# A change to a kernel

A Trainium2 kernel in Tile for eight cores. Each change is traced through the code before it is run; then its result is given, and at the end why.

## The inputs

From the reference program:

~~~python
kernel_name = 'mk_seq_postln_d2_jaxref_r8_17c5dd'
~~~

The reference program's inputs, by name, type and shape, before any split over the cores:

~~~text
L0_attn_x: bfloat16 [4, 512, 128]
L0_attn_Wq: bfloat16 [128, 128]
L0_attn_bq: bfloat16 [128]
L0_attn_Wk: bfloat16 [128, 32]
L0_attn_bk: bfloat16 [32]
L0_attn_Wv: bfloat16 [128, 32]
L0_attn_bv: bfloat16 [32]
L0_attn_ln_g: bfloat16 [128]
L0_attn_ln_b: bfloat16 [128]
L0_attn_Wo: bfloat16 [128, 128]
L0_attn_bo: bfloat16 [128]
L0_ffn_gate_w: bfloat16 [8, 128]
L0_ffn_w1: bfloat16 [8, 128, 704]
L0_ffn_w2: bfloat16 [8, 704, 128]
L0_ffn_w3: bfloat16 [8, 128, 704]
L1_attn_Wq: bfloat16 [128, 64]
L1_attn_Wk: bfloat16 [128, 64]
L1_attn_Wv: bfloat16 [128, 128]
L1_ffn_W1: bfloat16 [128, 512]
L1_ffn_b1: bfloat16 [512]
L1_ffn_quantum_phases: bfloat16 [512]
L1_ffn_quantum_weights_real: bfloat16 [512]
L1_ffn_quantum_weights_imag: bfloat16 [512]
L1_ffn_W2: bfloat16 [512, 128]
L1_ffn_b2: bfloat16 [128]
~~~

## The kernel

This version passes the check below. Lines that stand in the diff are not repeated here, as marked.

~~~python
import math
from concourse import bass, mybir
from concourse.libnrt import ArmIdentity, get_dma_mask_from_physical
ACT = mybir.ActivationFunctionType
ALU = mybir.AluOpType
AX = mybir.AxisListType.X
BF = mybir.dt.bfloat16
FH = mybir.dt.float16
F32 = mybir.dt.float32
I32 = mybir.dt.int32
# ... lines 11 to 16 stand in the diff
    return {"L0_attn_x": (("core_a", "core_b"), None, None)}
def _physical():
    table = {}
    for k in range(128):
        a = ArmIdentity(k, n=128)
        table[a.logical] = a.pa
    return table
def _mask(src, dst):
    return get_dma_mask_from_physical(src.phys, dst.phys)
def kernel(tc, ins, outs):
    nc = tc.nc
    out = outs[0]
    ins = {k: a[tuple(slice(None) for _ in a.shape)] for k, a in ins.items()}
    pas = _physical()
    x = ins["L0_attn_x"][0]
    v, g, s, pe = nc.vector, nc.gpsimd, nc.scalar, nc.tensor
    with (
        tc.tile_pool(name="const", bufs=1) as cp,
        tc.tile_pool(name="work", bufs=1) as wp,
        tc.tile_pool(name="rot", bufs=3) as rp,
        tc.tile_pool(name="psS", bufs=2, space=PSUM) as psS,
        tc.tile_pool(name="psO", bufs=2, space=PSUM) as psO,
        tc.tile_pool(name="psM", bufs=2, space=PSUM) as psM,
    ):
        def big(dt=F32):
            n = 1024 if dt == F32 else 2048
            return psS.tile([128, n], dt, tag="S", name="S")
        def mid(dt=F32):
            n = 512 if dt == F32 else 1024
            return psM.tile([128, n], dt, tag="M", name="M")
        xt = cp.tile([128, 4, 128], BF, name="xt")
        nc.sync.dma_start(out=xt[:], in_=x.rearrange("(p j) d -> p j d", j=4))
        wq = cp.tile([128, 128], BF, name="wq")
# ... lines 50 to 64 stand in the diff
        nc.sync.dma_start(out=lng[:], in_=ins["L0_attn_ln_g"].unsqueeze(1))
        lnb = cp.tile([128, 1], BF, name="lnb")
# ... lines 67 to 93 stand in the diff
                nc.sync.dma_start(out=w2m[r0:r0 + 64, 2 * i + half, :], in_=w2rows[k * 128 + r0:k * 128 + r0 + 64, :])
        wq1 = cp.tile([128, 64], BF, name="wq1")
        nc.sync.dma_start(out=wq1[:], in_=ins["L1_attn_Wq"][:, :])
        wk1 = cp.tile([128, 64], BF, name="wk1")
        nc.sync.dma_start(out=wk1[:], in_=ins["L1_attn_Wk"][:, :])
        wv1 = cp.tile([128, 128], BF, name="wv1")
# ... lines 100 to 201 stand in the diff
            pe.matmul(fp[:, 128:256], lhsT=lnbB[:], rhs=wo[:], start=True, stop=False)
# ... lines 203 to 212 stand in the diff
            sp = big()
            spv = sp[:].rearrange("p (g c) -> p g c", g=2)
            for gi in range(2):
                gg = 2 * gp + gi
                pe.matmul(
                    spv[:, gi, 0:4 * w].rearrange("p (h q) -> p h q", h=4),
                    lhsT=kT[32 * gg:32 * gg + 32, kb * 128:(kb + 1) * 128],
# ... lines 220 to 251 stand in the diff
        def transpose_to(dst, src):
            tp = mid(FH)
            pe.transpose(tp[:, 0:128], src, idh[:])
            v.tensor_copy(dst, tp[:, 0:128])
        def post_attn(t):
            rc = rp.tile([128, 16], F32, tag="rc", name="rc")
            v.reciprocal(rc[:], ovw[t][:, :, 8])
            o = rp.tile([128, 128], FH, tag="o", name="o")
            v.tensor_tensor(
# ... lines 261 to 276 stand in the diff
            v.memset(lg[:, 4:8], -3.0e38)
            v.tensor_copy(lg[:, 0:4], lp[:, 0:4])
            m8 = rp.tile([128, 8], F32, tag="m8", name="m8")
            v.max(m8[:], lg[:])
# ... lines 281 to 286 stand in the diff
            v.tensor_tensor(d[:, 2:3], d[:, 2:3], d[:, 3:4], ALU.subtract)
            c2 = rp.tile([128, 4], F32, tag="c2", name="c2")
            v.tensor_scalar(c2[:], lg[:, 0:4], m8[:, 1:2], d[:, 3:4], ALU.is_ge, ALU.mult)
            v.tensor_scalar(cw[:, t, :], lg[:, 0:4], m8[:, 0:1], d[:, 2:3], ALU.is_ge, ALU.mult)
            v.tensor_tensor(cw[:, t, :], cw[:, t, :], c2[:], ALU.add)
# ... lines 292 to 313 stand in the diff
                for e in range(e0, e1 + 1):
                    rhs = w2[:, k, :] if e0 == e1 else w2m[:, e, :]
                    pe.matmul(
# ... lines 317 to 372 stand in the diff
            s1, s2 = cc.sems
            for arm in tc.SwitchCoreId([ENG.Pool], n=128):
                peer = pas[arm.logical ^ 1]
                mk = _mask(arm.pa, peer)
                cc.remote_dma(x2R[:], x2T[:], remote_sem=s1, pid=peer.pnc, routing_id=peer.rid, dma_engine_mask=mk)
                cc.wait_inc(s1, mk.bit_count(), acquire=[x2R[:]])
            blocks = [(x2T, 0), (x2R, 0), (x2T, 1), (x2R, 1)]
            q1p = mid()
            pe.matmul(q1p[0:64, 0:256], lhsT=wq1[:], rhs=x2T[:].rearrange("d t q -> d (t q)"), start=True, stop=True)
            q1 = wp.tile([64, 256], FH, name="q1")
            v.tensor_copy(q1[:], q1p[0:64, 0:256])
# ... lines 384 to 389 stand in the diff
                s.activation(k1[:, o, :, :], kp1[0:64, 0:256].rearrange("d (t q) -> d t q", t=2), ACT.Copy)
                vp1 = mid()
                for t in range(2):
                    pe.matmul(vp1[:, t * 128:(t + 1) * 128], lhsT=src[:, t, :], rhs=wv1[:], start=True, stop=True)
                v.tensor_copy(v1[:, o::2, 0:128], vp1[:, 0:256].rearrange("p (t d) -> p t d", t=2))
            p1 = wp.tile([128, 2, 2, 256], BF, name="p1")
            for t in range(2):
                sp = big()
                w = 256 - 128 * t
                for o in range(2):
                    pe.matmul(sp[:, o * 512:o * 512 + w], lhsT=k1[:, o, t, :], rhs=q1[:, t * 128:256], start=True, stop=True)
                s.activation(
                    p1[:, t, :, 0:w], sp[:].rearrange("p (o c) -> p o c", o=2)[:, :, 0:w], ACT.Exp, scale=0.125)
                v.tensor_tensor(p1[:, t, 0, 0:128], p1[:, t, 0, 0:128], tri[:, 0:128], ALU.mult)
                v.tensor_tensor(p1[:, t, 1, 0:128], p1[:, t, 1, 0:128], omask[:], ALU.mult)
            x3 = wp.tile([128, 2, 128], FH, name="x3")
            x3T = wp.tile([128, 2, 128], FH, name="x3T")
            for t in range(2):
                o1 = psO.tile([128, 512], F32, tag="O", name="O")
                n = 0
                for kt in range(t + 1):
                    for o in range(2):
                        pe.matmul(
                            o1[:, 0:129], lhsT=p1[:, kt, o, (t - kt) * 128:(t - kt) * 128 + 128], rhs=v1[:, 2 * kt + o, 0:129],
                            start=n == 0, stop=n == 2 * t + 1,
                        )
                        n += 1
                rc = rp.tile([128, 1], F32, tag="rc1", name="rc1")
# ... lines 418 to 425 stand in the diff
            cyc = cp.tile([128, 2, 4], F32, name="cyc")
            ncy = cp.tile([128, 2, 4], I32, name="ncy")
            sc = cp.tile([128, 2, 4], F32, name="sc")
            I2P = 1.0 / (2 * math.pi)
            TWO_PI = 2 * math.pi * (1 - 1e-6)
            v.tensor_scalar(cyc[:, 0, :], th, I2P, None, ALU.mult)
            v.tensor_scalar(cyc[:, 1, :], th, I2P, 0.25, ALU.mult, ALU.add)
            v.tensor_copy(ncy[:], cyc[:])
            v.tensor_tensor(cyc[:], cyc[:], ncy[:], ALU.subtract)
            s.activation(sc[:], cyc[:], ACT.Sin, scale=TWO_PI)
            amp = cp.tile([128, 4], F32, name="amp")
            v.tensor_tensor(amp[:], sc[:, 1, :], wre, ALU.mult)
            am2 = cp.tile([128, 4], F32, name="am2")
            v.tensor_tensor(am2[:], sc[:, 0, :], wim, ALU.mult)
            v.tensor_tensor(amp[:], amp[:], am2[:], ALU.add)
            v.scalar_tensor_tensor(amp[:], amp[:], 0.1, wim, ALU.mult, ALU.mult)
            thc = cp.tile([128, 4], F32, name="thc")
            v.scalar_tensor_tensor(thc[:], b1f, 0.1 * I2P, cyc[:, 0, :], ALU.mult, ALU.add)
            thr = cp.tile([128, 4], F32, name="thr")
            v.tensor_scalar(thr[:], thc[:], TWO_PI, None, ALU.mult)
            act = wp.tile([128, 4, 2, 128], FH, name="act")
            for t in range(2):
                hp = mid()
                for k in range(4):
                    pe.matmul(hp[:, k * 128:(k + 1) * 128], lhsT=fw1[:, k * 128:(k + 1) * 128], rhs=x3T[:, t, :], start=True, stop=True)
                n = rp.tile([128, 4, 128], I32, tag="ni", name="ni")
                w = rp.tile([128, 4, 128], F32, tag="wr", name="wr")
                sn = rp.tile([128, 4, 128], BF, tag="sn", name="sn")
                u = rp.tile([128, 4, 128], FH, tag="u", name="u")
                hv = hp[:, 0:512].rearrange("p (k q) -> p k q", k=4)
                for k in range(4):
                    v.tensor_scalar(n[:, k, :], hv[:, k, :], 0.1 * I2P, thc[:, k:k + 1], ALU.mult, ALU.add)
                v.scalar_tensor_tensor(w[:], hv, 0.1 * I2P, n[:], ALU.mult, ALU.subtract)
                for k in range(4):
                    s.activation(sn[:, k, :], w[:, k, :], ACT.Sin, scale=TWO_PI, bias=thr[:, k:k + 1])
                for k in range(4):
                    v.scalar_tensor_tensor(u[:, k, :], sn[:, k, :], amp[:, k:k + 1], hv[:, k, :], ALU.mult, ALU.add)
                    v.tensor_scalar(act[:, k, t, :], u[:, k, :], b1f[:, k:k + 1], 0.0, ALU.add, ALU.max)
                yp = psO.tile([128, 512], F32, tag="O", name="O")
                pe.matmul(yp[:, 0:128], lhsT=ones[0:1, 0:128], rhs=fb2[:], start=True, stop=False)
                for k in range(4):
# ... lines 467 to 473 stand in the diff
                if r:
                    for t in range(2):
                        cc.remote_dma(
                            fin[:, r // 2, t, r % 2, :], fin[:, 0, t, 0, :], remote_sem=s2,
                            pid=root.pnc, routing_id=root.rid, dma_engine_mask=_mask(arm.pa, root),
                        )
                else:
                    total = sum(2 * _mask(pas[arm.logical + q], root).bit_count() for q in range(1, 8))
                    cc.wait_inc(s2, total, acquire=[fin[:]])
        with tc.If(nc.sync.partition_id() == 0):
            for b in range(4):
                nc.sync.dma_start(
                    out=out[b].rearrange("(t p c) d -> p t (c d)", t=2, c=2),
                    in_=fin[:, b].rearrange("p t c d -> p t (c d)"),
                )
~~~

## The check

Each version is built for the chip and then run in the instruction-level simulator with its race detector on. The run must end, and the outputs must be finite and agree with the reference within bounds. A version can fail by a data race, a semaphore race, a deadlock, NaN or inf, wrong values, a read of memory that it has not written, or a refusal by the build. The simulator fills memory that was never written with NaN and refuses most reads of bytes that still belong to an earlier tile. Tile gives a tile its slot at its first write; tiles of one tag take their slots in the order in which the code first writes them, while other ready work may be reordered; a deadlock over slots is found when the kernel is built. The race detector takes semaphore waits and drains, with what follows from them, as order. Queue order serves between TensorE's matmuls and transposes, except in the row-tile case below; on another engine it does not order a compute instruction's write after an earlier compute instruction's read, whatever the distance. It also counts as data races, when nothing orders them, two engines on one PSUM bank and 32-partition quadrant, reads included; two matmuls from different row tiles of one tiling mode into one bank and quadrant; and two Pool instructions in which different Q7 cores both read or both write the same 16 partitions, the cores being counted from each operand's start partition. A wait on an engine's compute instruction covers its earlier compute instructions. Most reads of SBUF or PSUM bytes last written under another tensor's name are refused, padding included.

## Change 1, to the kernel above

~~~diff
--- before.py
+++ after.py
@@ -11,6 +11,7 @@
 PSUM = bass.MemoryType.PSUM
 ENG = mybir.EngineType
 EPS = 1e-5
+TLIM = 75.0
 NCHUNK = 22
 HID = 704
 def input_shard_spec():
@@ -50,15 +51,20 @@
         s.dma_start(out=wq[:], in_=ins["L0_attn_Wq"][:, :])
         wk4 = cp.tile([128, 4, 32], BF, name="wk4")
         s.dma_start(out=wk4[:], in_=ins["L0_attn_Wk"].unsqueeze(1).to_broadcast([128, 4, 32]))
+        bqr = cp.tile([1, 128], BF, name="bqr")
+        s.dma_start(out=bqr[:], in_=ins["L0_attn_bq"].unsqueeze(0))
+        bkr = cp.tile([1, 4, 32], BF, name="bkr")
+        s.dma_start(out=bkr[:], in_=ins["L0_attn_bk"].unsqueeze(0).unsqueeze(0).to_broadcast([1, 4, 32]))
         wv = cp.tile([128, 32], BF, name="wv")
         s.dma_start(out=wv[:], in_=ins["L0_attn_Wv"][:, :])
-        bqb = cp.tile([128, 1], BF, name="bqb")
-        nc.sync.dma_start(out=bqb[:], in_=ins["L0_attn_bq"].unsqueeze(1))
-        bkb = cp.tile([128, 1], BF, name="bkb")
-        for r in range(4):
-            nc.sync.dma_start(out=bkb[32 * r:32 * r + 32, :], in_=ins["L0_attn_bk"].unsqueeze(1))
-        bvb = cp.tile([128, 32], BF, name="bvb")
-        s.dma_start(out=bvb[:], in_=ins["L0_attn_bv"].unsqueeze(0).to_broadcast([128, 32]))
+        bvr = cp.tile([1, 32], BF, name="bvr")
+        s.dma_start(out=bvr[:], in_=ins["L0_attn_bv"].unsqueeze(0))
+        cs = nc.sync.partition_id() % 2
+        xo = cp.tile([128, 2, 128], BF, name="xo")
+        nc.sync.dma_start(
+            out=xo[:],
+            in_=x.rearrange("(t p two) d -> two p t d", t=2, two=2)[bass.ds(cs, 1)].rearrange("o p t d -> (o p) t d"),
+        )
         wo = cp.tile([128, 128], BF, name="wo")
         nc.sync.dma_start(out=wo[:], in_=ins["L0_attn_Wo"][:, :])
         lng = cp.tile([128, 1], BF, name="lng")
@@ -67,27 +73,17 @@
         nc.sync.dma_start(out=lnb[:], in_=ins["L0_attn_ln_b"].unsqueeze(1))
         bo = cp.tile([1, 128], BF, name="bo")
         nc.sync.dma_start(out=bo[:], in_=ins["L0_attn_bo"].unsqueeze(0))
-        cs = nc.sync.partition_id() % 2
-        xo = cp.tile([128, 2, 128], BF, name="xo")
-        nc.sync.dma_start(
-            out=xo[:],
-            in_=x.rearrange("(t p two) d -> two p t d", t=2, two=2)[bass.ds(cs, 1)].rearrange("o p t d -> (o p) t d"),
-        )
         gwT = cp.tile([128, 4], BF, name="gwT")
         nc.sync.dma_start(out=gwT[:], in_=ins["L0_ffn_gate_w"][0:4, :].rearrange("e d -> d e"))
         w1 = cp.tile([128, 4, HID], BF, name="w1")
         w3 = cp.tile([128, 4, HID], BF, name="w3")
-        for e in range(4):
-            nc.sync.dma_start(out=w1[:, e, :], in_=ins["L0_ffn_w1"][e])
-            nc.sync.dma_start(out=w3[:, e, :], in_=ins["L0_ffn_w3"][e])
+        for e in (0, 2):
+            nc.sync.dma_start(out=w1[:, e:e + 2, :], in_=ins["L0_ffn_w1"][e:e + 2].rearrange("e d h -> d e h"))
+            nc.sync.dma_start(out=w3[:, e:e + 2, :], in_=ins["L0_ffn_w3"][e:e + 2].rearrange("e d h -> d e h"))
         w2 = cp.tile([128, NCHUNK, 128], BF, name="w2")
-        nc.sync.dma_start(
-            out=w2[:],
-            in_=ins["L0_ffn_w2"][0:4].rearrange("e h d -> (e h) d").rearrange("(k p) d -> p k d", p=128),
-        )
+        w2rows = ins["L0_ffn_w2"][0:4].rearrange("e h d -> (e h) d")
+        nc.sync.dma_start(out=w2[:], in_=w2rows.rearrange("(k p) d -> p k d", p=128))
         w2m = cp.tile([128, 4, 128], BF, name="w2m")
-        g.memset(w2m[:], 0.0)
-        w2rows = ins["L0_ffn_w2"][0:4].rearrange("e h d -> (e h) d")
         for i, k in enumerate((5, 16)):
             for half in range(2):
                 r0 = 64 * half
@@ -100,102 +96,98 @@
         nc.sync.dma_start(out=wv1[:], in_=ins["L1_attn_Wv"][:, :])
         fw1 = cp.tile([128, 512], BF, name="fw1")
         nc.sync.dma_start(out=fw1[:], in_=ins["L1_ffn_W1"][:, :])
+        fr = cp.tile([4, 4, 128], BF, name="fr")
+        for i, nm in enumerate(("b1", "quantum_phases", "quantum_weights_real", "quantum_weights_imag")):
+            nc.sync.dma_start(out=fr[:, i, :], in_=ins["L1_ffn_" + nm].rearrange("(k p) -> k p", p=128))
         fw2 = cp.tile([128, 4, 128], BF, name="fw2")
         nc.sync.dma_start(out=fw2[:], in_=ins["L1_ffn_W2"].rearrange("(k p) d -> p k d", p=128))
-        fb = cp.tile([128, 4, 4], BF, name="fb")
-        for i, nm in enumerate(("b1", "quantum_phases", "quantum_weights_real", "quantum_weights_imag")):
-            nc.sync.dma_start(out=fb[:, i, :], in_=ins["L1_ffn_" + nm].rearrange("(k p) -> p k", p=128))
         fb2 = cp.tile([1, 128], BF, name="fb2")
         nc.sync.dma_start(out=fb2[:], in_=ins["L1_ffn_b2"].unsqueeze(0))
-        ones = cp.tile([128, 132], BF, name="ones")
+        ones = cp.tile([128, 258], BF, name="ones")
         g.memset(ones[:], 1.0)
+        blk = cp.tile([128, 16], BF, name="blk")
+        g.affine_select(blk[:], ones[:, 0:16], pattern=[[-8, 16]], compare_op=ALU.is_ge, fill=0.0, base=0, channel_multiplier=1)
+        g.affine_select(blk[:], blk[:], pattern=[[8, 16]], compare_op=ALU.is_ge, fill=0.0, base=7, channel_multiplier=-1)
         idb = cp.tile([128, 128], BF, name="idb")
         g.affine_select(idb[:], ones[:, 0:128], pattern=[[1, 128]], compare_op=ALU.is_equal, fill=0.0, base=0, channel_multiplier=-1)
+        tri = cp.tile([128, 132], BF, name="tri")
+        g.affine_select(tri[:], ones[:, 0:132], pattern=[[1, 132]], compare_op=ALU.is_ge, fill=0.0, base=0, channel_multiplier=-1)
         idh = cp.tile([128, 128], FH, name="idh")
         g.tensor_copy(idh[:], idb[:])
-        tri = cp.tile([128, 132], BF, name="tri")
-        g.affine_select(tri[:], ones[:], pattern=[[1, 132]], compare_op=ALU.is_ge, fill=0.0, base=0, channel_multiplier=-1)
-        tri1 = cp.tile([128, 132], BF, name="tri1")
-        g.affine_select(tri1[:], ones[:], pattern=[[1, 132]], compare_op=ALU.is_ge, fill=0.0, base=-1, channel_multiplier=-1)
-        hm = cp.tile([128, 4], F32, name="hm")
-        hmt = cp.tile([128, 4, 32], F32, name="hmt")
-        g.memset(hmt[:], 0.0)
-        for h in range(4):
-            g.memset(hmt[:, h, 8 * h:8 * h + 8], 1.0)
-        hb = cp.tile([128, 4, 4, 32], BF, name="hb")
-        for r in range(4):
-            g.tensor_copy(hb[:, :, r, :], hmt[:])
+        va = wp.tile([128, 4, 4, 9], FH, name="va")
+        g.memset(va[:], 1.0)
         nhalf = cp.tile([128, 2], F32, name="nhalf")
         g.memset(nhalf[:], -0.5)
         ebase = cp.tile([128, 2], F32, name="ebase")
         g.memset(ebase[:], math.e)
-        pcid = pe.partition_id() % 2
-        vcid = v.partition_id() % 2
-        junk = cp.tile([128, 4, 128], BF, name="junk")
-        v.tensor_tensor(junk[:], hb[:].rearrange("p h r c -> p h (r c)"), idb[:].unsqueeze(1).to_broadcast([128, 4, 128]), ALU.mult)
-        v.tensor_reduce(hm[:], junk[:], axis=AX, op=ALU.add)
-        qs = cp.tile([128, 4], F32, name="qs")
-        v.tensor_scalar(qs[:], hm[:], 1.0 / math.sqrt(8.0), None, ALU.mult)
-        qb = cp.tile([128, 4], F32, name="qb")
-        bqf = cp.tile([128, 1], F32, name="bqf")
-        v.tensor_copy(bqf[:], bqb[:])
-        v.tensor_scalar(qb[:], qs[:], bqf[:], None, ALU.mult)
-        bkf = cp.tile([128, 1], F32, name="bkf")
-        v.tensor_copy(bkf[:], bkb[:])
-        cmask = cp.tile([128, 64], BF, name="cmask")
-        v.tensor_copy(
-            cmask[:],
-            tri[:, 0:130].rearrange("p (i two) -> p i two", two=2)[:, 0:64, bass.ds(vcid, 1)].rearrange("p i o -> p (i o)"),
-        )
-        omask = cp.tile([128, 128], BF, name="omask")
-        v.tensor_copy(omask[:], tri1[:, bass.ds(vcid, 128)])
-        xT = wp.tile([128, 512], BF, name="xT")
-        xTp = mid(BF)
-        for j in range(4):
-            pe.transpose(xTp[:, j * 128:(j + 1) * 128], xt[:, j, :], idb[:])
-        xTv = xT[:].rearrange("d (p j) -> d j p", j=4)
-        v.tensor_copy(xTv[:, 0:2, :], xTp[:, 0:256].rearrange("d (j p) -> d j p", j=2))
-        s.activation(xTv[:, 2:4, :], xTp[:, 256:512].rearrange("d (j p) -> d j p", j=2), ACT.Copy)
-        qp = mid()
-        pe.matmul(
-            qp[:, 0:256], lhsT=wq[:],
-            rhs=xT[:].rearrange("d (i two) -> d i two", two=2)[:, :, bass.ds(pcid, 1)].rearrange("d i o -> d (i o)"),
-            start=True, stop=True,
-        )
-        kp = big()
-        pe.matmul(kp[:, 0:512], lhsT=wk4[:].rearrange("d r c -> d (r c)"), rhs=xT[:], start=True, stop=True)
-        vp = big()
-        for kb in range(4):
-            pe.matmul(vp[:, kb * 32:(kb + 1) * 32], lhsT=xT[:, kb * 128:(kb + 1) * 128], rhs=wv[:], start=True, stop=True)
-        qz = wp.tile([128, 4, 256], FH, name="qz")
-        kT = wp.tile([128, 512], FH, name="kT")
-        v.tensor_scalar(kT[:, 0:256], kp[:, 0:256], bkf[:], None, ALU.add)
-        for h in range(4):
-            if h % 2:
-                v.tensor_scalar(qz[:, h, :], qp[:, 0:256], qs[:, h:h + 1], qb[:, h:h + 1], ALU.mult, ALU.add)
-            else:
-                s.activation(qz[:, h, :], qp[:, 0:256], ACT.Identity, scale=qs[:, h:h + 1], bias=qb[:, h:h + 1])
-        v.tensor_scalar(kT[:, 256:512], kp[:, 256:512], bkf[:], None, ALU.add)
-        va = wp.tile([128, 4, 4, 9], FH, name="va")
-        v.memset(va[:], 1.0)
-        v.tensor_tensor(
-            va[:, :, :, 0:8],
-            vp[:, 0:128].rearrange("p (k h d) -> p k h d", k=4, h=4),
-            bvb[:].rearrange("p (h d) -> p h d", h=4).unsqueeze(1).to_broadcast([128, 4, 4, 8]),
-            ALU.add,
-        )
-        wg = cp.tile([128, 128], F32, name="wg")
+        tri1 = cp.tile([128, 132], BF, name="tri1")
+        g.affine_select(tri1[:], ones[:, 0:132], pattern=[[1, 132]], compare_op=ALU.is_ge, fill=0.0, base=-1, channel_multiplier=-1)
+        avg = cp.tile([128, 128], FH, name="avg")
+        g.memset(avg[:], 1.0 / 128)
         lngf = cp.tile([128, 1], F32, name="lngf")
         g.tensor_copy(lngf[:], lng[:])
+        wg = cp.tile([128, 128], F32, name="wg")
         g.tensor_scalar(wg[:], wo[:], lngf[:], None, ALU.mult)
         wgh = cp.tile([128, 128], FH, name="wgh")
         g.tensor_copy(wgh[:], wg[:])
         lnbB = cp.tile([128, 128], BF, name="lnbB")
         g.tensor_copy(lnbB[:], lnb[:].to_broadcast([128, 128]))
-        avg = cp.tile([128, 128], FH, name="avg")
-        g.memset(avg[:], 1.0 / 128)
         wc = cp.tile([128, 128], FH, name="wc")
         xr = cp.tile([128, 2, 128], F32, name="xr")
+        pcid = pe.partition_id() % 2
+        vcid = v.partition_id() % 2
+        hm = cp.tile([128, 4], F32, name="hm")
+        hmq = cp.tile([128, 4], F32, name="hmq")
+        cmask = cp.tile([128, 64], BF, name="cmask")
+        omask = cp.tile([128, 128], BF, name="omask")
+        bqk = cp.tile([128, 2], F32, name="bqk")
+        xT = wp.tile([128, 512], BF, name="xT")
+        qz = wp.tile([128, 4, 256], FH, name="qz")
+        kT = wp.tile([128, 512], FH, name="kT")
+        oacc = [psO.tile([128, 512], F32, tag="O", name="O") for _ in range(2)]
+        ovw = [o[:, 0:144].rearrange("p (a b) -> p a b", b=9) for o in oacc]
+        def prologue():
+            v.tensor_reduce(hm[:], blk[:].rearrange("p (r h) -> p h r", h=4), axis=AX, op=ALU.add)
+            v.tensor_scalar(hmq[:], hm[:], 1.0 / math.sqrt(8.0), None, ALU.mult)
+            bp = mid()
+            pe.matmul(bp[:, 0:1], lhsT=bqr[:], rhs=ones[0:1, 0:1], start=True, stop=True)
+            pe.matmul(bp[:, 1:2], lhsT=bkr[:].rearrange("o r c -> o (r c)"), rhs=ones[0:1, 0:1], start=True, stop=True)
+            xTp = mid(BF)
+            for j in range(4):
+                pe.transpose(xTp[:, j * 128:(j + 1) * 128], xt[:, j, :], idb[:])
+            xTv = xT[:].rearrange("d (p j) -> d j p", j=4)
+            v.tensor_copy(xTv[:, 0:2, :], xTp[:, 0:256].rearrange("d (j p) -> d j p", j=2))
+            s.activation(xTv[:, 2:4, :], xTp[:, 256:512].rearrange("d (j p) -> d j p", j=2), ACT.Copy)
+            v.tensor_copy(bqk[:], bp[:, 0:2])
+            qk = big()
+            pe.matmul(
+                qk[:, 0:256], lhsT=wq[:],
+                rhs=xT[:].rearrange("d (i two) -> d i two", two=2)[:, :, bass.ds(pcid, 1)].rearrange("d i o -> d (i o)"),
+                start=True, stop=True,
+            )
+            wkf = wk4[:].rearrange("d r c -> d (r c)")
+            pe.matmul(qk[:, 512:768], lhsT=wkf, rhs=xT[:, 0:256], start=True, stop=True)
+            kp = mid()
+            pe.matmul(kp[:, 0:256], lhsT=wkf, rhs=xT[:, 256:512], start=True, stop=True)
+            vp = mid()
+            for kb in range(4):
+                pe.matmul(vp[:, kb * 32:(kb + 1) * 32], lhsT=xT[:, kb * 128:(kb + 1) * 128], rhs=wv[:], start=True, stop=False)
+                pe.matmul(vp[:, kb * 32:(kb + 1) * 32], lhsT=ones[0:1, 0:128], rhs=bvr[:], start=False, stop=True)
+            def qmask(t):
+                v.scalar_tensor_tensor(
+                    qz[:, :, t * 128:(t + 1) * 128],
+                    qk[:, t * 128:(t + 1) * 128].unsqueeze(1).to_broadcast([128, 4, 128]), bqk[:, 0:1],
+                    hmq[:].unsqueeze(2).to_broadcast([128, 4, 128]), ALU.add, ALU.mult,
+                )
+            qmask(0)
+            s.activation(kT[:, 0:256], qk[:, 512:768], ACT.Identity, bias=bqk[:, 1:2])
+            v.tensor_copy(
+                cmask[:],
+                tri[:, 0:130].rearrange("p (i two) -> p i two", two=2)[:, 0:64, bass.ds(vcid, 1)].rearrange("p i o -> p (i o)"),
+            )
+            v.tensor_copy(va[:, :, :, 0:8], vp[:, 0:128].rearrange("p (k h d) -> p k h d", k=4, h=4))
+            qmask(1)
+            v.tensor_scalar(kT[:, 256:512], kp[:, 0:256], bqk[:, 1:2], None, ALU.add)
         def fold_wo():
             fp = mid()
             pe.matmul(fp[:, 0:128], lhsT=avg[:], rhs=wgh[:], start=True, stop=True)
@@ -203,10 +195,11 @@
             pe.matmul(fp[:, 128:256], lhsT=ones[0:1, 0:128], rhs=bo[:], start=False, stop=True)
             v.tensor_tensor(wc[:], wg[:], fp[:, 0:128], ALU.subtract)
             v.tensor_tensor(xr[:], xo[:], fp[:, 128:256].unsqueeze(1).to_broadcast([128, 2, 128]), ALU.add)
-        oacc = [psO.tile([128, 512], F32, tag="O", name="O") for _ in range(2)]
-        ovw = [o[:, 0:144].rearrange("p (a b) -> p a b", b=9) for o in oacc]
         first = [True, True]
-        def attn_chunk(t, kb, gp):
+        chunks = [(t, kb, gp) for t in range(2) for kb in range(2 * t + 2) for gp in range(2)]
+        sps = {}
+        def scores(i):
+            t, kb, gp = chunks[i]
             half = kb == 2 * t + 1
             w = 64 if half else 128
             q0 = t * 128 + (64 if half else 0)
@@ -220,32 +213,39 @@
                     rhs=qz[32 * gg:32 * gg + 32, :, q0:q0 + w],
                     start=True, stop=True,
                 )
+            sps[i] = spv
+        def expo(i):
+            t, kb, gp = chunks[i]
+            w = 64 if kb == 2 * t + 1 else 128
             pt = rp.tile([128, 2, 4 * w], BF, tag=f"p{w}", name="pt")
-            s.activation(pt[:], spv[:, :, 0:4 * w], ACT.Exp)
+            s.activation(pt[:], sps[i][:, :, 0:4 * w], ACT.Exp)
             ptv = pt[:].rearrange("p g (h q) -> p (g h) q", h=4)
             if kb >= 2 * t:
                 d = ptv[:, :, 0:64]
                 v.tensor_tensor(d, d, cmask[:].unsqueeze(1).to_broadcast([128, 8, 64]), ALU.mult)
+            sps[i] = ptv
+        def attv(i):
+            t, kb, gp = chunks[i]
+            half = kb == 2 * t + 1
+            w = 64 if half else 128
             for j in range(8):
-                hh = 8 * gp + j
-                last = half and hh == 15
                 pe.matmul(
-                    ovw[t][128 - w:128, hh, :],
-                    lhsT=ptv[:, j, :], rhs=va[:, kb, j % 4, :],
+                    ovw[t][128 - w:128, 8 * gp + j, :],
+                    lhsT=sps[i][:, j, :], rhs=va[:, kb, j % 4, :],
                     start=first[t], stop=half, skip_group_check=True,
                 )
                 first[t] = False
-        def layer_norm(dst, src, tag):
+        def stats(src):
             st = rp.tile([128, 6], F32, tag="st", name="st")
             mv = rp.tile([128, 2], F32, tag="mv", name="mv")
             rs = rp.tile([128, 1], F32, tag="rs", name="rs")
             v.bn_stats(st[:], src)
             v.bn_aggr(mv[:], st[:])
-            g.tensor_scalar(rs[:], mv[:, 1:2], EPS, None, ALU.add)
-            g.tensor_tensor(rs[:], rs[:], nhalf[:, 0:1], ALU.pow)
-            if dst is not None:
-                v.tensor_scalar(dst, src, mv[:, 0:1], rs[:], ALU.subtract, ALU.mult)
-            return rs
+            v.tensor_scalar(mv[:, 1:2], mv[:, 1:2], EPS, None, ALU.add)
+            g.tensor_tensor(rs[:], mv[:, 1:2], nhalf[:, 0:1], ALU.pow)
+            return mv, rs
+        def norm(dst, src, mr):
+            v.tensor_scalar(dst, src, mr[0][:, 0:1], mr[1][:], ALU.subtract, ALU.mult)
         x1 = wp.tile([128, 2, 128], FH, name="x1")
         x1T = wp.tile([128, 2, 128], FH, name="x1T")
         cw = wp.tile([128, 2, 4], F32, name="cw")
@@ -261,16 +261,29 @@
                 o[:].rearrange("p (a b) -> p a b", b=8), ovw[t][:, :, 0:8],
                 rc[:].unsqueeze(2).to_broadcast([128, 16, 8]), ALU.mult,
             )
+            yield
+            st = rp.tile([128, 6], F32, tag="st", name="st")
+            mv = rp.tile([128, 2], F32, tag="mv", name="mv")
+            rs = rp.tile([128, 1], F32, tag="rs", name="rs")
             oT = rp.tile([128, 128], FH, tag="oT", name="oT")
-            transpose_to(oT[:], o[:])
-            rs = layer_norm(None, o[:], "a")
+            tp = mid(FH)
+            pe.transpose(tp[:, 0:128], o[:], idh[:])
+            v.bn_stats(st[:], o[:])
+            v.bn_aggr(mv[:], st[:])
+            v.tensor_scalar(mv[:, 1:2], mv[:, 1:2], EPS, None, ALU.add)
+            g.tensor_tensor(rs[:], mv[:, 1:2], nhalf[:, 0:1], ALU.pow)
+            v.tensor_copy(oT[:], tp[:, 0:128])
+            yield
             ap = mid()
             pe.matmul(ap[:, 0:128], lhsT=oT[:], rhs=wc[:], start=True, stop=True)
             xp = rp.tile([128, 128], F32, tag="xp", name="xp")
             v.scalar_tensor_tensor(xp[:], ap[:, 0:128], rs[:], xr[:, t, :], ALU.mult, ALU.add)
-            layer_norm(x1[:, t, :], xp[:], "b")
+            mr = stats(xp[:])
+            yield
+            norm(x1[:, t, :], xp[:], mr)
+            yield
             transpose_to(x1T[:, t, :], x1[:, t, :])
-        def gate(t):
+            yield
             lp = mid()
             pe.matmul(lp[:, 0:4], lhsT=x1T[:, t, :], rhs=gwT[:], start=True, stop=True)
             lg = rp.tile([128, 8], F32, tag="lg", name="lg")
@@ -281,6 +294,7 @@
             d = rp.tile([128, 4], F32, tag="d", name="d")
             v.tensor_tensor(d[:, 0:1], m8[:, 1:2], m8[:, 0:1], ALU.subtract)
             g.tensor_tensor(d[:, 1:2], ebase[:, 0:1], d[:, 0:1], ALU.pow)
+            yield
             v.tensor_scalar(d[:, 2:3], d[:, 1:2], 1.0, None, ALU.add)
             v.reciprocal(d[:, 2:3], d[:, 2:3])
             v.tensor_tensor(d[:, 3:4], d[:, 1:2], d[:, 2:3], ALU.mult)
@@ -292,22 +306,39 @@
         w1f = w1[:].rearrange("d e h -> d (e h)")
         w3f = w3[:].rearrange("d e h -> d (e h)")
         hT = wp.tile([128, 2, NCHUNK, 128], BF, name="hT")
-        h1s = wp.tile([128, NCHUNK, 128], BF, name="h1s")
-        h3s = wp.tile([128, NCHUNK, 128], BF, name="h3s")
         groups = [(k, min(4, NCHUNK - k)) for k in range(0, NCHUNK, 4)]
-        def up(dst, wf, t, k0, n):
-            for k in range(n):
-                c = (k0 + k) * 128
-                pe.matmul(dst[:, k * 128:(k + 1) * 128], lhsT=wf[:, c:c + 128], rhs=x1T[:, t, :], start=True, stop=True)
-        def moe_up_early(t):
-            for k0, n in groups:
-                for wf, dst in ((w1f, h1s), (w3f, h3s)):
-                    hp = mid()
-                    up(hp, wf, t, k0, n)
-                    v.tensor_copy(dst[:, k0:k0 + n, :], hp[:, 0:n * 128].rearrange("p (k q) -> p k q", k=n))
-        yacc = [None, None]
-        def down(t, k0, n):
+        ups, yacc, accs = {}, {}, {}
+        x2 = wp.tile([128, 2, 128], FH, name="x2")
+        x2T = wp.tile([128, 2, 128], FH, name="x2T")
+        x2R = wp.tile([128, 2, 128], FH, name="x2R")
+        seq = [(t, gi) for t in range(2) for gi in range(6)]
+        def up(i):
+            t, gi = seq[i]
+            k0, n = groups[gi]
+            hp = big()
+            for b, wf in ((0, w1f), (512, w3f)):
+                for k in range(n):
+                    c = (k0 + k) * 128
+                    pe.matmul(hp[:, b + k * 128:b + (k + 1) * 128], lhsT=wf[:, c:c + 128], rhs=x1T[:, t, :], start=True, stop=True)
+            ups[i] = hp
+        def gated(i):
+            t, gi = seq[i]
+            k0, n = groups[gi]
+            hp = ups[i]
+            si = rp.tile([128, 512], BF, tag="si", name="si")
+            s.activation(si[:, 0:n * 128], hp[:, 0:n * 128], ACT.Silu)
+            v.tensor_tensor(
+                hT[:, t, k0:k0 + n, :].rearrange("p k q -> p (k q)"), si[:, 0:n * 128],
+                hp[:, 512:512 + n * 128], ALU.mult,
+            )
+        def down(i):
+            t, gi = seq[i]
+            k0, n = groups[gi]
+            if gi == 0:
+                yacc[t] = psO.tile([128, 512], F32, tag="O", name="O")
+                accs[t] = x1[:, t, :]
             y = yacc[t]
+            done = []
             for k in range(k0, k0 + n):
                 lo, hi = k * 128, (k + 1) * 128
                 e0, e1 = lo // HID, (hi - 1) // HID
@@ -317,56 +348,67 @@
                         y[:, e * 128:(e + 1) * 128], lhsT=hT[:, t, k, :], rhs=rhs,
                         start=lo <= e * HID, stop=hi >= (e + 1) * HID, skip_group_check=True,
                     )
-        def moe_rest_early(t):
-            yacc[t] = psO.tile([128, 512], F32, tag="O", name="O")
-            for k0, n in groups:
-                s.activation(h1s[:, k0:k0 + n, :], h1s[:, k0:k0 + n, :], ACT.Silu)
-                v.tensor_tensor(hT[:, t, k0:k0 + n, :], h1s[:, k0:k0 + n, :], h3s[:, k0:k0 + n, :], ALU.mult)
-                down(t, k0, n)
-        def moe_direct(t):
-            yacc[t] = psO.tile([128, 512], F32, tag="O", name="O")
-            for k0, n in groups:
-                hp = big()
-                up(hp[:, 0:512], w1f, t, k0, n)
-                up(hp[:, 512:1024], w3f, t, k0, n)
-                si = rp.tile([128, 512], BF, tag="si", name="si")
-                s.activation(si[:, 0:n * 128], hp[:, 0:n * 128], ACT.Silu)
-                v.tensor_tensor(
-                    hT[:, t, k0:k0 + n, :].rearrange("p k q -> p (k q)"), si[:, 0:n * 128],
-                    hp[:, 512:512 + n * 128], ALU.mult,
-                )
-                down(t, k0, n)
-        x2 = wp.tile([128, 2, 128], FH, name="x2")
-        x2T = wp.tile([128, 2, 128], FH, name="x2T")
-        x2R = wp.tile([128, 2, 128], FH, name="x2R")
-        def combine(t):
-            y = yacc[t]
-            acc = x1[:, t, :]
-            for e in range(4):
-                nx = rp.tile([128, 128], F32, tag="xp", name="xp")
-                v.scalar_tensor_tensor(nx[:], y[:, e * 128:(e + 1) * 128], cw[:, t, e:e + 1], acc, ALU.mult, ALU.add)
-                acc = nx[:]
-            layer_norm(x2[:, t, :], acc, "c")
-            transpose_to(x2T[:, t, :], x2[:, t, :])
-        with tc.manual_schedule(engines={ENG.Activation}):
-            for kb in range(2):
-                for gp in range(2):
-                    attn_chunk(0, kb, gp)
-            fold_wo()
-            post_attn(0)
-            gate(0)
-            for kb in range(4):
-                for gp in range(2):
-                    attn_chunk(1, kb, gp)
+                    if hi >= (e + 1) * HID:
+                        done.append(e)
+            return done
+        def combine(t, e):
+            nx = rp.tile([128, 128], F32, tag="xp", name="xp")
+            v.scalar_tensor_tensor(nx[:], yacc[t][:, e * 128:(e + 1) * 128], cw[:, t, e:e + 1], accs[t], ALU.mult, ALU.add)
+            accs[t] = nx[:]
+        def drive(gen):
+            if gen is not None:
+                return next(gen, None)
+        order = {ENG.PE, ENG.Activation, ENG.DVE}
+        with tc.manual_schedule(engines=order):
+            prologue()
+            scores(0)
+            scores(1)
+            chain = None
+            for i in range(12):
+                expo(i)
+                if i + 2 < 12:
+                    scores(i + 2)
+                attv(i)
+                if i == 1:
+                    fold_wo()
+                if i == 3:
+                    chain = post_attn(0)
+                drive(chain)
             s.preload_act_table(ACT.Silu)
-            moe_up_early(0)
-            post_attn(1)
-            gate(1)
-            moe_rest_early(0)
-            combine(0)
-            moe_direct(1)
-            combine(1)
+            for _ in chain:
+                pass
+            chain = post_attn(1)
+            drive(chain)
+            up(0)
+            pend = {}
+            drive(chain)
+            fin_chain = None
+            for i in range(12):
+                if i + 1 < 12:
+                    if i + 1 == 6:
+                        for _ in chain:
+                            pass
+                    up(i + 1)
+                gated(i)
+                if i < 6:
+                    drive(chain)
+                if i:
+                    t = seq[i - 1][0]
+                    for e in down(i - 1):
+                        pend.setdefault(t, []).append(e)
+                        combine(t, e)
+                    if i == 6:
+                        mr = stats(accs[0])
+                    if i == 7:
+                        norm(x2[:, 0, :], accs[0], mr)
+                    if i == 8:
+                        transpose_to(x2T[:, 0, :], x2[:, 0, :])
+            for e in down(11):
+                combine(1, e)
             s.preload_act_table(ACT.Exp)
+            mr = stats(accs[1])
+            norm(x2[:, 1, :], accs[1], mr)
+            transpose_to(x2T[:, 1, :], x2[:, 1, :])
         fin = wp.tile([128, 4, 2, 2, 128], BF, name="fin")
         cc_cm = tc.collective(replica_groups=[list(range(8))], sems=2, shared_outs=[x2R[:], fin[:]])
         with cc_cm as cc:
@@ -384,6 +426,7 @@
             k1 = wp.tile([64, 2, 2, 128], FH, name="k1")
             v1 = wp.tile([128, 4, 132], BF, name="v1")
             v.memset(v1[:, :, 128:132], 1.0)
+            v.tensor_copy(omask[:], tri1[:, bass.ds(vcid, 128)])
             for src, o in ((x2T, 0), (x2R, 1)):
                 kp1 = mid()
                 pe.matmul(kp1[0:64, 0:256], lhsT=wk1[:], rhs=src[:].rearrange("d t q -> d (t q)"), start=True, stop=True)
@@ -418,8 +461,11 @@
                 v.reciprocal(rc[:], o1[:, 128:129])
                 xp = rp.tile([128, 128], F32, tag="xp", name="xp")
                 v.scalar_tensor_tensor(xp[:], o1[:, 0:128], rc[:], x2[:, t, :], ALU.mult, ALU.add)
-                layer_norm(x3[:, t, :], xp[:], "d")
+                norm(x3[:, t, :], xp[:], stats(xp[:]))
                 transpose_to(x3T[:, t, :], x3[:, t, :])
+            fb = cp.tile([128, 4, 4], BF, name="fb")
+            for i, nm in enumerate(("b1", "quantum_phases", "quantum_weights_real", "quantum_weights_imag")):
+                nc.sync.dma_start(out=fb[:, i, :], in_=ins["L1_ffn_" + nm].rearrange("(k p) -> p k", p=128))
             fbf = cp.tile([128, 4, 4], F32, name="fbf")
             v.tensor_copy(fbf[:], fb[:])
             b1f, th, wre, wim = (fbf[:, i, :] for i in range(4))
@@ -467,7 +513,7 @@
                     pe.matmul(yp[:, 0:128], lhsT=act[:, k, t, :], rhs=fw2[:, k, :], start=False, stop=k == 3)
                 xp = rp.tile([128, 128], F32, tag="xp", name="xp")
                 v.tensor_tensor(xp[:], yp[:, 0:128], x3[:, t, :], ALU.add)
-                layer_norm(fin[:, 0, t, 0, :], xp[:], "e")
+                norm(fin[:, 0, t, 0, :], xp[:], stats(xp[:]))
             for arm in tc.SwitchCoreId([ENG.Pool], n=128):
                 r = arm.logical % 8
                 root = pas[arm.logical - r]
~~~

### Trace

1. The hunks in order.
 - Constants: adds `TLIM`, which no printed line uses.
 - Loads: `bqr`, `bkr`, `bvr` rows on one partition replace the columns `bqb`, `bkb`, `bvb`; the `xo` load moves up.
 - Weights: `w1`/`w3` go two experts per DMA; `w2rows` moves above the `w2` load; `g.memset(w2m[:], 0.0)` goes.
 - Constants on Pool: `blk` replaces `hb`/`hmt`; `ones` grows to 258 columns; `va` gets its memset on Pool; `fr` is new.
 - `prologue()`: new PSUM tiles `bp`, `xTp`, `kp`, `vp` (tag M) and `qk` (tag S).
 - Attention splits into `scores`, `expo`, `attv`; `post_attn` becomes a generator that includes the gate.
 - MoE: `h1s`/`h3s` go; `up`, `gated`, `down`, `combine` are pipelined over 12 steps.
 - The manual schedule now covers PE, Activation and DVE.
 - Tail: `omask` and the `fb` load move into the collective block; `layer_norm` becomes `norm` plus `stats`.

2. Row biases. `bp[:, 0:1]` gets `bqr` transposed by a K=1 matmul, and `bp[:, 1:2]` gets `bkr` repeated four times. Both start at partition 0, so they share a row tile. The second `start=True` clears the bank's bits but, as the PSUM page of the Trainium skill states, not the data, so column 0 survives. `v.tensor_copy(bqk[:], bp[:, 0:2])` follows both. In `vp`, each `kb` group opens with `wv` and closes with `bvr` before the next opens, so no open group loses its bits.

3. Head mask. `blk[p, c]` keeps 1 where `p - 8c >= 0` and `7 - p + 8c >= 0`, hence c = p // 8. With c = 4r + h, the reduce over r gives `hm[p, h] = 1` for (p // 8) % 4 = h. For p = 0 that is h = 0; p = 40 gives c = 5, h = 1; p = 127 gives c = 15, h = 3. `qmask` computes (q + bq) · hm / sqrt 8, the value the old `qs`/`qb` pair gave. Only one tensor input, `qk`, is in PSUM, and `hmq` is in SBUF, which is legal for VectorE.

4. Could the three fixed orders lock over slots? Tag M has two: `bp`, `xTp`, then `kp` needs `bp`, whose reader `bqk` precedes it in the code; `vp` needs `xTp`, whose two copies also precede it. Tag S has two: `qk`, score 0, then score 1 reuses `qk`'s slot after all of the prologue's readers; score 2 comes after `expo(0)`; score 11 after `expo(9)`. `up(1)` takes the slot freed by the last exponentials, and `up(i + 1)` needs `gated(i - 1)`, issued one trip earlier. Tag O: `yacc[0]` replaces `oacc[0]`, read in chain 0, which is exhausted before; `yacc[1]` first appears in `down(6)` at trip 7, after chain 1 has run out at trip 5. Every release stands earlier in program order, so no cycle appears.

5. Two engines on one PSUM bank. `gated` has Activation read `hp[:, 0:512]`, the first 2 KiB bank, and DVE read `hp[:, 512:1024]`, the second. In the prologue, `qk[:, 0:256]` and `qk[:, 512:768]` lie in different banks likewise. `xTp` is read by DVE and Activation in one bank; these are accesses within one Tile tensor, which Tile serialises per bank. The two row groups of a score write `spv[:, 0]` and `spv[:, 1]`, separate banks.

6. Rotating tiles. Tag `xp` has three slots: chain 1's `xp` is read by `norm` at trip 1, and `combine(0, 0)` first allocates at trip 2. At trip 6 `combine(0, 3)` leaves `accs[0]` in the newest `xp`, `stats` reads it there, and `norm` reads it at trip 7. `down(6)` at trip 7 completes no expert, since chunks 0 to 3 end at 512 < 704, so no new `xp` intervenes. These hold.

7. Who writes `w2m` now? With the memset gone, the remaining writer is `out=w2m[r0:r0 + 64, 2 * i + half, :]`. The trips are:
 - i=0, half=0: partitions 0–63, column 0;
 - i=0, half=1: partitions 64–127, column 1;
 - i=1, half=0: partitions 0–63, column 2;
 - i=1, half=1: partitions 64–127, column 3.
 Each column therefore has 64 partitions with no writer: 64–127 in columns 0 and 2, 0–63 in columns 1 and 3. Both the loop and the load block are fully printed, and no other line writes `w2m`.

8. Are those halves read? In `down`, `rhs = w2[:, k, :] if e0 == e1 else w2m[:, e, :]`. For k=0, lo=0, hi=128, e0=e1=0, so `w2` is used. For k=5, lo=640, hi=768, e0 = 640 // 704 = 0 and e1 = 767 // 704 = 1, so both `w2m[:, 0, :]` and `w2m[:, 1, :]` are read. For k=16, lo=2048, hi=2176, e0=2 and e1=3, so columns 2 and 3 follow. For k=21, lo=2688, hi=2816, e0=e1=3. The left operand is `hT[:, t, k, :]`, all 128 partitions, so the contraction spans the unwritten half. Nothing in the operands narrows it: the zeros were what kept expert 1's hidden rows out of expert 0's sum. `down(1)`, called at trip 2, covers k=4 to 7 and meets k=5 first, on every core and schedule. `w2m` is a fresh tile of the one-buffer `const` pool, so its unwritten halves hold the simulator's NaN fill.

9. Consequence of the read. A NaN weight row makes `yacc[0][:, 0:128]` NaN whatever `hT` holds, and `combine(0, 0)` would carry it through `x2` to the output. The read of the unwritten rows comes before that.

10. Remaining places. `va` is set to 1 whole on Pool before `va[:, :, :, 0:8]` is overwritten, so column 8 has a writer. `omask` is written before its use in the `p1` product. `fb` is loaded before `fbf` copies it. `fr` is written and never read. `w1[:, e:e + 2, :]` for e = 0 and 2 covers all four experts.

11. Weighing. Slots, banks, masks and rotating buffers close from the printed lines. The one certain fault is the removed `g.memset(w2m[:], 0.0)`: the first matmul for k=5 reads `w2m[64:128, 0, :]`, which nothing writes. The forecast is a failure by a read of never-written memory, with NaN downstream as the same fault's later face.

Verdict before the run: it reads memory that it has not written, or goes out of bounds (chance of passing: 3 in 100).

### Result

The version read memory that it had not written, or went out of bounds.

~~~text
concourse.bass_interp.WorkerFailure: Worker process crashed during simulation: 1 (exit code 1), 2 (exit code 1), 3 (exit code 1), 4 (exit code 1), 5 (exit code 1), 6 (exit code 1), 7 (exit code 1), 8 (exit code 1)
Worker 1 raised RuntimeError: Attempt to read data for sbuf tensor w2m_148 (id: 22) accessed memory that's partially uninitialized
(The other workers' errors are in this exception's `raised`, and on stderr.)
~~~

## Trying a fix

Steps 7 and 8 found this fault: the message's `w2m_148` is the tile `w2m`, partially uninitialized in its unloaded halves, and worker 1 names it. The repair can supply zeros there before the loads; one whole memset starts at partition 0 and needs no contraction split into row tiles.

~~~diff
--- before.py
+++ after.py
@@ -85,4 +85,5 @@
         nc.sync.dma_start(out=w2[:], in_=w2rows.rearrange("(k p) d -> p k d", p=128))
         w2m = cp.tile([128, 4, 128], BF, name="w2m")
+        g.memset(w2m[:], 0.0)
         for i, k in enumerate((5, 16)):
             for half in range(2):
~~~

The memset writes all 128 partitions of the four columns, and the four loads, traced after it, overwrite only their 64 rows, so every row that `down` reads is defined. No tile or byte is added. The line stood in the passing kernel. The risk left is a fault that the crash hid: a race or wrong values in the pipelined MoE or the tail. The slots and start flags recounted in the trace hold, so passing is likely. Chance of passing: 88 in 100.

The patched version passed the check.

The run confirms that with every byte of `w2m` written first the check passes; the patched version was not run on a chip. The patch cures the fault. It gives up one part of the change, the removed memset, and the four `w2m` loads wait for Pool again. The forecast speaks of "start flags recounted in the trace"; the trace recounts only those of `bp` and `vp`, not those of `down`.

## Why change 1 failed

The rule that decides the case is the check's: a matmul's read may touch only bytes that the version has written. Before the change, `g.memset(w2m[:], 0.0)` ahead of the partial loads protected these lines. On a chip the contraction would also cover all 128 partitions by the code, so leftover SBUF contents would multiply real `hT` rows into `yacc`.

The trace in hindsight. The forecast before the run was right, and steps 7 and 8 decided it.

Four details are false. Step 1 lists "the columns `bqb`, `bkb`, `bvb`", but `bvb` was [128, 32]. It calls `xTp`, `kp` and `vp` new, but all three stood in the passing kernel, `xTp` under tag M and the other two under tag S. It puts `fr` among the constants on Pool, but `nc.sync.dma_start` loads it. Step 4 says chain 1 "has run out at trip 5". The generator has six yields: two are reached before the loop and four at trips 0 to 3, so it ends at trip 4 and the drain at trip 5 finds nothing. The slot argument stands.

The patched version puts back only the zeros and passes, so in the simulator the doubts of steps 2 to 6 and 10 are settled for these inputs.

To carry over. When a change removes a whole-tile memset ahead of partial loads, list which partitions of each column still have a writer, and compare them with the partitions and columns that every later read of that tile spans, matmul operands included.
